# A change to a kernel

A Trainium2 kernel in raw Bass. Each change is traced through the code before it is run; then its result is given, and at the end why.

## The inputs

From the reference program:

~~~python
kernel_name = 'mk_adj_preln_d4_adj_r2_94daf9'
~~~

The reference program's inputs, by name, type and shape:

~~~text
x: float32 [32, 256, 512]
adj: float32 [256, 256]
L0_gnn_wq: float32 [256]
L0_gnn_wk: float32 [256]
L0_gnn_bm: float32 [256]
L1_gnn_W_lang: float32 [512, 512]
L1_gnn_W_grav: float32 [512, 512]
L1_gnn_W_V: float32 [512, 512]
L1_gnn_W_O: float32 [512, 512]
L1_gnn_gate_logit: float32 []
L1_gnn_log_sigma: float32 []
L2_gnn_bias: float32 [512]
L3_gnn_wq: float32 [256]
L3_gnn_wk: float32 [256]
L3_gnn_bm: float32 [256]
~~~

## The kernel

This version passes the check below. Parts that the changes do not touch are left out, as marked.

~~~python
from contextlib import ExitStack
import concourse.bass as bass
from concourse import mybir
F32 = mybir.dt.float32
F32R = mybir.dt.float32r
ALU = mybir.AluOpType
ACT = mybir.ActivationFunctionType
AX = mybir.AxisListType
P = 128
LN_EPS = 1e-5
NORM_EPS = 1e-8
SLOPE = 0.01
FIRST_LOOPED = 4
SMALL_LOADS = 10
def emit(nc, x, adj, wq0, wk0, bm0, w_lang, w_grav, w_v, w_o, gate, log_sigma, bias2, wq3, wk3, bm3, out):
    B, C, N = x.shape
    CT = C // P
    NT = N // P
    D = N
    DT = D // P
    YC = C + 2
# ... lines 22 to 25 left out
    with ctx:
# ... lines 27 to 34 left out
        ones = sb("ones", [P, P])
        ones_r = sb("ones_r", [P, P], F32R)
        wy = split("wy", [P, CT, YC])
        wk_rep = [split(f"wk_rep{a}", [P, CT, P]) for a in range(2)]
# ... lines 39 to 43 left out
        bias_row = sb("bias_row", [P, N])
        lang_t = split("lang_t", [P, DT, D])
# ... lines 46 to 50 left out
        inv_var = scal[:, 2:3]
        w_l = scal[:, 5:6]
        x_a = sb("x_a", [P, 2, CT, N])
        x_b = sb("x_b", [P, CT, N])
        norm = sb("norm", [P, CT, N])
        norm_1 = sb("norm_1", [P, CT, N])
        h_a = split("h_a", [P, CT, N])
        h_b = split("h_b", [P, CT, N])
# ... lines 59 to 63 left out
        q_col = sb("q_col", [P, 2, NT])
        q_max1 = sb("q_max1", [P, 2])
        q_max = sb("q_max", [P, 2])
# ... lines 67 to 69 left out
        u_row = sb("u_row", [P, N])
        v_row = sb("v_row", [P, N])
        e_full = sb("e_full", [P, NT, N])
        e_hl = [split(f"e{a}", [P, NT, N]) for a in range(2)]
        rec = sb("rec", [P, N])
# ... lines 75 to 79 left out
        k_t = [t[:, 0:CT, :] for t in z_g]
        diag_l = sb("diag_l", [P, CT, P])
        diag_g = sb("diag_g", [P, CT, P])
        diag_n = sb("diag_n", [P, CT, P])
# ... lines 84 to 86 left out
        adj_scaled = sb("adj_scaled", [P, CT, C])
        mix_l = sb("mix_l", [P, CT, C])
        mix_g = sb("mix_g", [P, CT, C])
# ... lines 90 to 93 left out
        room = [x_a[:, :, :, :].rearrange("p a t n -> p (a t) n"), o_buf[:, :, :, :].rearrange("p a t n -> p (a t) n")]
        adj_in = norm[:, 0, :].rearrange("p (t c) -> p t c", t=CT)
        w_o_t = e_full
        w2_full = mix_l
        ps_a = ps("ps_a", [P, 2, 512])
        ps_b = ps("ps_b", [P, 2, 512])
# ... lines 100 to 114 stand in the diff
        def one(name):
            return ctx.enter_context(nc.semaphore(name))
        def by_attention(name):
            return [one(f"{name}_{a}") for a in range(2)]
        def by_layer(name):
            return [one(f"{name}_{layer}") for layer in range(4)]
# ... lines 121 to 135 left out
        zl_done = one("zl_done")
        zg_done = one("zg_done")
        l2_done = one("l2_done")
# ... lines 139 to 143 left out
        grav_arg = one("grav_arg")
        grav_exp = one("grav_exp")
        adj_scale = one("adj_scale")
# ... lines 147 to 155 left out
        kt_hi = one("kt_hi")
        kt_lo = one("kt_lo")
        pv_hi = one("pv_hi")
        pv_lo = one("pv_lo")
# ... lines 160 to 162 left out
        zl_lo = one("zl_lo")
        zg_hi = one("zg_hi")
        zg_lo = one("zg_lo")
        x1_done = one("x1_done")
        x2_done = one("x2_done")
        x_bias = one("x_bias")
        x3_done = one("x3_done")
        x4_done = one("x4_done")
# ... lines 171 to 173 left out
        keys_done = by_attention("keys_done")
# ... lines 175 to 182 left out
        y_lo = by_attention("y_lo")
        row_clamped = by_attention("row_clamped")
# ... lines 185 to 192 left out
        log_sum = by_attention("log_sum")
        rec_done = by_attention("rec_done")
        o_scaled = by_attention("o_scaled")
# ... lines 196 to 200 left out
        norm_done = by_layer("norm_done")
        h_hi = by_layer("h_hi")
        h_lo = by_layer("h_lo")
# ... lines 204 to 213 left out
        def exists(e):
            return not isinstance(e, int) or 0 <= e < B
        def later(e):
            return not isinstance(e, int) or e > 0
        block = ctx.enter_context(nc.Block())
        @block.sync
        def _(sp):
            sp.dma_start(adj_in, adj.rearrange("(t p) c -> p t c", p=P)).then_inc(setup_load[0], 16)
            for a, (wq, wk, bm) in enumerate(((wq0, wk0, bm0), (wq3, wk3, bm3))):
                sp.dma_start(wqk_col[:, a, 0, :], wq.rearrange("(t p) -> p t", p=P), allow_slow_non_contiguous=True).then_inc(setup_load[0], 16)
                sp.dma_start(wqk_col[:, a, 1, :], wk.rearrange("(t p) -> p t", p=P), allow_slow_non_contiguous=True).then_inc(setup_load[0], 16)
                sp.dma_start(bm_col[:, a, :], bm.rearrange("(t p) -> p t", p=P), allow_slow_non_contiguous=True).then_inc(setup_load[0], 16)
            sp.dma_start(scal[:, 0:1], gate.partition_broadcast(P)).then_inc(setup_load[0], 16)
            sp.dma_start(scal[:, 1:2], log_sigma.partition_broadcast(P)).then_inc(setup_load[0], 16)
            sp.dma_start(bias_row[:, :], bias2.partition_broadcast(P)).then_inc(setup_load[0], 16)
            for n, w in enumerate((w_lang, w_grav, w_o, w_v)):
                if n >= 2:
                    sp.wait_ge(setup_pe, 1 + 2 * (n - 1))
                sp.dma_start(room[n % 2], w.rearrange("(t p) d -> p t d", p=P)).then_inc(setup_load[1 + n % 2], 16)
            def body(b, k, turn):
# ... lines 234 to 240 stand in the diff
                if exists(b - 2):
                    sp.wait_ge(x4_done, b - 1)
                    sp.dma_start(out_view[b - 2], o_buf[:, 1, :, :]).then_inc(stored, 16)
            steps(sp, body)
            sp.wait_ge(stored, 16 * B)
        @block.tensor
        def _(pe):
            def passes(out, left, right, start, stop):
                nc.tensor.matmul(out, left[0], right[0], start=start, stop=False, skip_group_check=True)
                nc.tensor.matmul(out, left[0], right[1], start=False, stop=False, skip_group_check=True)
                return nc.tensor.matmul(out, left[1], right[0], start=False, stop=stop, skip_group_check=True)
            def transposed(bank_pair, w, half):
# ... lines 253 to 257 left out
            def setup():
# ... lines 259 to 266 left out
                transposed(ps_a, room[0], 0).then_inc(setup_pe, 1)
                transposed(ps_b, room[0], 1).then_inc(setup_pe, 1)
                pe.wait_ge(setup_load[2], 16)
                transposed(ps_c, room[1], 0).then_inc(setup_pe, 1)
                pe.wait_ge(setup_lo, 2)
                transposed(ps_a, room[1], 1).then_inc(setup_pe, 1)
                pe.wait_ge(setup_load[1], 32)
                pe.wait_ge(setup_lo, 3)
                transposed(ps_b, room[0], 0).then_inc(setup_pe, 1)
                pe.wait_ge(setup_lo, 4)
                transposed(ps_c, room[0], 1).then_inc(setup_pe, 1)
# ... lines 278 to 280 left out
                for half, pair in ((0, ps_a), (1, ps_b)):
                    for q in range(2):
                        c = (2 * half + q) * P
                        for t in range(DT):
                            last = nc.tensor.matmul(pair[:, q, :], room[1][:, t, c:c + P], w_o_t[:, t, :],
                                                    start=(t == 0), stop=(t == DT - 1))
                    last.then_inc(setup_pe, 1)
            def project(a, e):
# ... lines 289 to 324 stand in the diff
                    for n in range(NT):
                        last = passes(ps_o[a][:, o, :], [v[:, n, o * P:(o + 1) * P] for v in y[a]],
                                      [v[:, n, :] for v in e_hl[a]], n == 0, n == NT - 1)
                last.then_inc(o_done[a], 1)
# ... lines 329 to 335 stand in the diff
                            last = passes(gram[:, n, :], [v[:, t, n * P:(n + 1) * P] for v in z],
                                          [v[:, t, :] for v in z], n == 0 and t == 0, t == DT - 1)
                last.then_inc(gram_done, 1)
            def gram_rows(e):
                pe.wait_ge(diags, e + 1)
                for n in range(CT):
                    last = nc.tensor.matmul(gram_g[:, n, :], ones[:, :], diag_g[:, :, :].rearrange("p t c -> p (t c)"),
# ... lines 343 to 367 stand in the diff
                    for t in range(CT):
                        last = passes(ps_b[:, n, :], [v[:, t, n * P:(n + 1) * P] for v in k_t],
                                      [v[:, t, :] for v in pv], t == 0, t == CT - 1)
                last.then_inc(kp_done, 1)
            def turn_h(e):
                pe.wait_ge(norm_done[1], e + 1)
                for t in range(DT):
                    for n in range(CT):
                        last = nc.tensor.transpose(ps_ht[:, t, n * P:(n + 1) * P], norm_1[:, n, t * P:(t + 1) * P],
                                                   ident[:, :])
                last.then_inc(ht_done, 1)
            def fixed(e):
                pe.wait_ge(h_lo[2], e + 1)
# ... lines 381 to 387 stand in the diff
                    for t in range(DT):
                        last = passes(target[:, o, :], [w[:, t, o * P:(o + 1) * P] for w in weight_t],
                                      [v[:, t, :] for v in h_t], o % 2 == 0 and t == 0, t == DT - 1)
                last.then_inc(done, 1)
            def body(b, k, turn):
                if exists(b):
# ... lines 394 to 419 stand in the diff
        def _(act):
            def setup():
                nc.scalar.preload_act_table_set("natural_log_exp_and_others")
                act.wait_ge(setup_load[0], SMALL_LOADS * 16)
                nc.scalar.activation(scal[:, 2:3], scal[:, 1:2], ACT.Exp, scale=-2.0)
                nc.scalar.activation(scal[:, 3:4], scal[:, 0:1], ACT.Exp, scale=-1.0)
                nc.scalar.copy(wqk[0][:, :, :, :], wqk_col[:, :, :, :]).then_inc(setup_scal, 1)
                act.wait_ge(setup_pe, 1)
                nc.scalar.copy(wy[0][:, :, 0:C], ps_6[:, :].rearrange("p (t c) -> p t c", t=CT)).then_inc(setup_hi, 1)
                for n in range(8):
                    act.wait_ge(setup_pe, n + 2)
                    rows = slice(2 * (n % 2), 2 * (n % 2) + 2)
                    target = (lang_t[0], grav_t[0], w_o_t, vo_t[0])[n // 2]
                    source = (ps_a, ps_b, ps_c, ps_a, ps_b, ps_c, ps_a, ps_b)[n]
                    nc.scalar.copy(target[:, rows, :], source[:, :, :]).then_inc(setup_hi, 1)
            def projected(a, e):
                act.wait_ge(q_read[a], e + 1)
# ... lines 437 to 443 stand in the diff
                    act.wait_ge(e_23[a], e)
                nc.scalar.activation(exp_q[:, a, :], q_sub[:, a, :], ACT.Exp)
                nc.scalar.activation(exp_sq[:, a, :], q_sub[:, a, :], ACT.Exp, scale=SLOPE).then_inc(exp_q_done[a], 1)
                act.wait_ge(row_clamped[a], e + 1)
                nc.scalar.activation(v_row[:, :], v_row[:, :], ACT.Exp, scale=SLOPE - 1.0)
                nc.scalar.activation(u_row[:, :], u_row[:, :], ACT.Exp, scale=1.0 - SLOPE).then_inc(row_exped[a], 1)
            def e_high(a, e):
                act.wait_ge(e_01[a], e + 1)
                nc.scalar.copy(e_hl[a][0][:, 0:2, :], e_full[:, 0:2, :]).then_inc(e_hi_01[a], 1)
                act.wait_ge(e_23[a], e + 1)
                nc.scalar.copy(e_hl[a][0][:, 2:4, :], e_full[:, 2:4, :]).then_inc(e_hi_23[a], 1)
            def inverse_sums(a, e):
                act.wait_ge(sums_done[a], e + 1)
                if a == 0 and later(e - 2):
                    act.wait_ge(o_scaled[1], e - 2)
                elif a == 0 and later(e):
                    act.wait_ge(o_scaled[0], e)
                if a == 1 and exists(e + 2):
# ... lines 462 to 468 stand in the diff
                act.wait_ge(o_scaled[a], e + 1)
                for o in range(CT):
                    last = nc.scalar.activation(o_buf[:, a, o, :], o_buf[:, a, o, :], ACT.Relu,
                                                bias=bm_col[:, a, o:o + 1])
                last.then_inc(o_relu[a], 1)
            def h_high(layer, e):
# ... lines 475 to 509 stand in the diff
                if exists(b):
                    act.wait_ge(ht_done, b + 1)
# ... lines 512 to 529 stand in the diff
        def _(dve):
            def low(out_lo, full, hi):
                return nc.vector.tensor_tensor(out_lo, full, hi.bitcast(F32), ALU.subtract)
            def setup():
                nc.vector.memset(eps_col[:, :], LN_EPS)
                nc.vector.memset(mhalf_col[:, :], -0.5)
                nc.vector.memset(ones[:, :], 1.0).then_inc(setup_dve, 1)
                dve.wait_ge(setup_dve, 1)
                nc.vector.tensor_copy(ones_r[:, :], ones[:, :]).then_inc(setup_const, 1)
                dve.wait_ge(setup_ident, 2)
                nc.vector.tensor_scalar(off_diag[:, :], ident[:, :], -1.0, 1.0, ALU.mult, ALU.add)
                dve.wait_ge(setup_scal, 1)
                low(wqk[1][:, :, :, :], wqk_col[:, :, :, :], wqk[0][:, :, :, :])
# ... lines 543 to 566 left out
                low(wy[1][:, :, 0:C], ps_6[:, :].rearrange("p (t c) -> p t c", t=CT), wy[0][:, :, 0:C]).then_inc(setup_lo, 1)
                for n in (0, 1, 2, 3, 6, 7):
# ... lines 569 to 572 left out
                    low(target[1][:, rows, :], source[:, :, :], target[0][:, rows, :]).then_inc(setup_lo, 1)
            def norm_stats(layer, e, x_in):
                for t in range(CT):
                    last = nc.vector.bn_stats(stats[:, layer, t, :], x_in[:, t, :])
                last.then_inc(stats_done[layer], 1)
                dve.wait_ge(stats_done[layer], e + 1)
                if later(e):
                    dve.wait_ge(norm_done[layer], e)
                dve.sem_inc(dve_go, 1)
                for t in range(CT):
                    last = nc.vector.bn_aggr(mean_var[:, layer, t, :], stats[:, layer, t, :])
                last.then_inc(mean_var_done[layer], 1)
            def normalise(layer, e, x_in):
                dve.wait_ge(rstd_done[layer], e + 1)
# ... lines 587 to 601 stand in the diff
                    last = nc.vector.tensor_scalar(target[:, t, :], x_in[:, t, :], mean_var[:, layer, t, 0:1],
                                                   rstd[:, layer, t:t + 1], ALU.subtract, ALU.mult)
# ... lines 604 to 610 stand in the diff
                                               ALU.max, ALU.subtract).then_inc(h_lo[layer], 1)
            def projected(a, e):
                dve.wait_ge(y_done[a], e + 1)
# ... lines 614 to 620 stand in the diff
                    dve.wait_ge(q_all[a], e)
# ... lines 622 to 628 stand in the diff
                    dve.wait_ge(exp_q_done[a], e)
                nc.vector.tensor_scalar(q_sub[:, a, :], q_col[:, a, :], q_max[:, a:a + 1], None,
# ... lines 631 to 646 stand in the diff
                dve.wait_ge(exp_q_done[a], e + 1)
                dve.wait_ge(row_exped[a], e + 1)
                other_rows_used(a, e, e_lo_01)
                other_rows_used(a, e, e_lo_23)
                for n in range(NT):
                    last = nc.vector.tensor_scalar(e_full[:, n, :], v_row[:, :], exp_sq[:, a, n:n + 1], None, ALU.mult)
                last.then_inc(e_v[a], 1)
                dve.wait_ge(e_v[a], e + 1)
                for n in range(NT):
                    last = nc.vector.scalar_tensor_tensor(e_full[:, n, :], u_row[:, :], exp_q[:, a, n:n + 1],
                                                          e_full[:, n, :], ALU.mult, ALU.max)
                    if n == 1:
                        last.then_inc(e_01[a], 1)
                last.then_inc(e_23[a], 1)
                dve.wait_ge(e_hi_01[a], e + 1)
                low(e_hl[a][1][:, 0:2, :], e_full[:, 0:2, :], e_hl[a][0][:, 0:2, :]).then_inc(e_lo_01[a], 1)
            def gram_diagonals(e):
                dve.wait_ge(gram_done, e + 1)
                if later(e):
                    dve.wait_ge(sq_added, e)
                    dve.wait_ge(norms2, e)
                eye = ident[:, :].unsqueeze(1).to_broadcast([P, CT, P])
                nc.vector.tensor_tensor(diag_l[:, :, :], diagonal_blocks(ps_b[:, 0, :]), eye, ALU.mult)
                nc.vector.scalar_tensor_tensor(diag_g[:, :, :], diagonal_blocks(ps_b[:, 1, :]), -0.5, eye,
                                               ALU.mult, ALU.mult).then_inc(diags, 1)
                dve.wait_ge(diags, e + 1)
                nc.vector.reduce_sum(norm2[:, :], diag_l[:, :, :], axis=AX.X)
                nc.vector.reduce_sum(half_sq[:, :], diag_g[:, :, :], axis=AX.X).then_inc(norms2, 1)
                dve.wait_ge(norms2, e + 1)
                nc.vector.tensor_scalar_max(norm2[:, :], norm2[:, :], NORM_EPS * NORM_EPS).then_inc(norm_clamped, 1)
            def mixing(e):
# ... lines 678 to 680 left out
                for t in range(CT):
                    last = nc.vector.tensor_scalar(diag_n[:, t, :], ident[:, :], inv_norm[:, t:t + 1], None, ALU.mult)
# ... lines 683 to 685 left out
                nc.vector.tensor_scalar(weight[:, 0:CT], inv_norm[:, :], w_l, None, ALU.mult).then_inc(weighted, 1)
# ... lines 687 to 689 left out
                for n in range(CT):
                    last = nc.vector.tensor_scalar(mix_g[:, n, :], gram_g[:, n, :], half_sq[:, n:n + 1], 0.0,
                                                   ALU.add, ALU.min)
                last.then_inc(grav_arg, 1)
                dve.wait_ge(norms_spread, e + 1)
# ... lines 695 to 701 stand in the diff
                    dve.wait_ge(deg_inv, e)
                for n in range(CT):
                    last = nc.vector.scalar_tensor_tensor(mix_l[:, n, :], gram_l[:, n, :], 0.0, adj_scaled[:, n, :],
                                                          ALU.max, ALU.mult, accum_out=degree[:, n:n + 1])
                last.then_inc(mixed_l, 1)
                dve.wait_ge(grav_exp, e + 1)
                for n in range(CT):
                    last = nc.vector.scalar_tensor_tensor(mix_g[:, n, :], mix_g[:, n, :], 1.0, adj_off[:, n, :],
                                                          ALU.mult, ALU.mult, accum_out=degree[:, CT + n:CT + n + 1])
                last.then_inc(mixed_g, 1)
                dve.wait_ge(mixed_g, e + 1)
                nc.vector.tensor_tensor(degree[:, 0:CT], degree[:, 0:CT], inv_norm[:, :], ALU.mult).then_inc(degrees, 1)
# ... lines 714 to 718 left out
                nc.vector.tensor_tensor(coef[:, :], degree_inv[:, :], weight[:, :], ALU.mult).then_inc(coefs, 1)
# ... lines 720 to 724 left out
                for n in range(CT):
                    last = nc.vector.scalar_tensor_tensor(mix_l[:, n, :], mix_l[:, n, :], coef[:, n:n + 1],
                                                          mix_g[:, n, :], ALU.mult, ALU.add)
                last.then_inc(k_done, 1)
            def scale_out(a, e):
                dve.wait_ge(rec_done[a], e + 1)
                dve.wait_ge(o_done[a], e + 1)
                if a == 0 and later(e):
                    dve.wait_ge(x1_done, e)
                if a == 1 and later(e):
                    dve.wait_ge(stored, 16 * e)
# ... lines 736 to 755 stand in the diff
                    nc.vector.tensor_tensor(x_now, x_now, o_buf[:, 0, :, :], ALU.add).then_inc(x1_done, 1)
# ... lines 757 to 774 stand in the diff
                                                   ps_c[:, :, :].rearrange("p q c -> p (q c)"), 0.0,
# ... lines 776 to 805 stand in the diff
        def _(pool):
            def setup():
# ... lines 808 to 813 left out
            def largest_query(a, e):
                pool.wait_ge(q_maxed[a], e + 1)
                if later(e):
                    pool.wait_ge(row_clamped[a], e)
                pool.sem_inc(pool_go, 1)
                nc.gpsimd.partition_all_reduce(q_max[:, a:a + 1], q_max1[:, a:a + 1], P, bass.bass_isa.ReduceOp.max).then_inc(q_all[a], 1)
            def e_low(a, e):
                pool.wait_ge(e_hi_23[a], e + 1)
                nc.gpsimd.tensor_tensor(e_hl[a][1][:, 2:4, :], e_full[:, 2:4, :], e_hl[a][0][:, 2:4, :].bitcast(F32),
                                        ALU.subtract).then_inc(e_lo_23[a], 1)
            def deviation(layer, e):
                pool.wait_ge(mean_var_done[layer], e + 1)
                if later(e):
                    pool.wait_ge(rstd_done[layer], e)
                nc.gpsimd.tensor_tensor(var_eps[:, layer, :], mean_var[:, layer, :, 1], eps_col[:, :],
                                        ALU.add).then_inc(var_eps_done[layer], 1)
                pool.wait_ge(var_eps_done[layer], e + 1)
                if later(e):
                    pool.wait_ge(norm_done[layer], e)
# ... lines 833 to 842 stand in the diff
                if exists(b - 1):
                    pool.wait_ge(norm_clamped, b)
# ... lines 845 to 863 stand in the diff
            steps(pool, body)
_INPUTS = ["x", "adj", "L0_gnn_wq", "L0_gnn_wk", "L0_gnn_bm", "L1_gnn_W_lang", "L1_gnn_W_grav", "L1_gnn_W_V",
# ... lines 866 to 882 left out
~~~

## The check

Each version is built for the chip and then run in the instruction-level simulator with its race detector on. The run must end, and the outputs must be finite and agree with the reference within bounds. A version can fail by a data race, a semaphore race, a deadlock, NaN or inf, wrong values, a read of memory that it has not written, or a refusal by the build. The simulator fills memory that was never written with NaN and refuses most reads of bytes that still belong to an earlier tile.

## Change 1, to the kernel above

~~~diff
--- before.py
+++ after.py
@@ -100,15 +100,16 @@
         ps_c = ps("ps_c", [P, 2, 512])
         ps_6 = ps("ps_6", [P, 512])
         ps_7 = ps("ps_7", [P, 512])
-        ps_y = [(ps_a, ps_c), (ps_c, ps_b)]
-        ps_row = [ps_7, ps_6]
+        ps_y = [ps_a, ps_c]
+        ps_keys = [ps_7, ps_6]
+        ps_sums = ps_6
         ps_o = [ps_c, ps_a]
-        ps_zl = ps_c[:, :, :].rearrange("p q (t c) -> p (q t) c", t=2)
-        ps_zg = ps_a[:, :, :].rearrange("p q (t c) -> p (q t) c", t=2)
-        ps_ht = ps_zl
+        ps_zl = ps_a[:, :, :].rearrange("p q (t c) -> p (q t) c", t=2)
+        ps_zg = ps_c[:, :, :].rearrange("p q (t c) -> p (q t) c", t=2)
+        ps_ht = ps_zg
         gram_l = ps_b[:, 0, :].rearrange("p (t c) -> p t c", t=CT)
         gram_g = ps_b[:, 1, :].rearrange("p (t c) -> p t c", t=CT)
-        ps_kt = ps_6[:, :].rearrange("p (t c) -> p t c", t=CT)
+        ps_kt = ps_7[:, :].rearrange("p (t c) -> p t c", t=CT)
         ps_setup = [ps_a, ps_b, ps_c]
         def diagonal_blocks(bank):
             return bank.rearrange("p (u w) -> p u w", w=P)[:, 0:4:3, :]
@@ -234,7 +235,8 @@
                 next_k, next_turn = (1, turn) if k == 0 else (0, turn + 1)
                 if exists(b + 1):
                     if later(b):
-                        sp.wait_ge(x3_done, b)
+                        sp.wait_ge(x_bias, b)
+                        sp.wait_ge(norm_done[2], b)
                     else:
                         sp.wait_ge(setup_pe, 7)
                     sp.dma_start(x_a[:, next_k, :, :], x_view[b + 1]).then_inc(loaded[next_k], 16)
@@ -289,36 +291,45 @@
                 h = (h_a, h_b)[a]
                 pe.wait_ge(h_lo[(0, 3)[a]], e + 1)
                 if a == 0 and later(e):
-                    pe.wait_ge(zg_lo, e)
-                if a == 0 and later(e - 1):
-                    pe.wait_ge(y_lo[1], e - 1)
-                if a == 1:
-                    pe.wait_ge(x3_done, e + 1)
+                    pe.wait_ge(zl_lo, e)
+                if a == 1 and exists(e + 2):
+                    pe.wait_ge(y_lo[0], e + 3)
+                elif a == 1 and exists(e + 1):
+                    pe.wait_ge(zg_lo, e + 2)
+                elif a == 1:
+                    pe.wait_ge(o_scaled[1], e)
                 for n in range(NT):
-                    if a == 1 and n == 0 and exists(e + 1):
-                        pe.wait_ge(zl_lo, e + 2)
+                    if a == 0 and n == 2 and later(e):
+                        pe.wait_ge(zg_lo, e)
                     for t in range(CT):
-                        last = passes(ps_y[a][n // 2][:, n % 2, 0:YC],
+                        last = passes(ps_y[n // 2][:, n % 2, 0:YC],
                                       [x[:, t, n * P:(n + 1) * P] for x in h], [w[:, t, :] for w in wy],
                                       t == 0, t == CT - 1)
                 last.then_inc(y_done[a], 1)
-                if a == 0 and later(e):
-                    pe.wait_ge(log_sum[0], e)
+                if a == 0 and later(e - 1):
+                    pe.wait_ge(kt_lo, e - 1)
                 if a == 1 and later(e):
                     pe.wait_ge(log_sum[1], e)
                 for t in range(CT):
-                    last = passes(ps_row[a][:, :], [w[:, t, :] for w in wk_rep[a]], [x[:, t, :] for x in h],
+                    last = passes(ps_keys[a][:, :], [w[:, t, :] for w in wk_rep[a]], [x[:, t, :] for x in h],
                                   t == 0, t == CT - 1)
                 last.then_inc(keys_done[a], 1)
             def attend(a, e):
                 pe.wait_ge(e_lo_01[a], e + 1)
                 pe.wait_ge(e_lo_23[a], e + 1)
                 pe.wait_ge(y_lo[a], e + 1)
+                if a == 0 and later(e - 1):
+                    pe.wait_ge(y_lo[1], e - 1)
+                    pe.wait_ge(row_clamped[1], e - 1)
+                elif a == 0 and later(e):
+                    pe.wait_ge(log_sum[0], e)
                 if a == 1 and exists(e + 1):
                     pe.wait_ge(pv_lo, e + 2)
+                if a == 1 and exists(e + 2):
+                    pe.wait_ge(log_sum[0], e + 3)
                 for n in range(NT):
                     for half in range(2):
-                        last = nc.tensor.matmul(ps_row[a][:, :], ones_r[:, :], e_hl[a][half][:, n, :],
+                        last = nc.tensor.matmul(ps_sums[:, :], ones_r[:, :], e_hl[a][half][:, n, :],
                                                 start=(n == 0 and half == 0), stop=(n == NT - 1 and half == 1))
                 last.then_inc(sums_done[a], 1)
                 for o in range(CT):
@@ -329,7 +340,7 @@
             def grams(e):
                 pe.wait_ge(zg_lo, e + 1)
                 if later(e):
-                    pe.wait_ge(y_lo[1], e)
+                    pe.wait_ge(x3_done, e)
                 for gram, z in ((gram_l, z_l), (gram_g, z_g)):
                     for n in range(CT):
                         for t in range(DT):
@@ -343,25 +354,30 @@
                                             start=False, stop=True, skip_group_check=True)
                 last.then_inc(sq_added, 1)
                 pe.wait_ge(norm_diag, e + 1)
-                if later(e):
-                    pe.wait_ge(row_clamped[1], e)
-                nc.tensor.matmul(ps_6[:, 0:C], ones[:, :], diag_n[:, :, :].rearrange("p t c -> p (t c)"),
+                if exists(e + 1):
+                    pe.wait_ge(row_clamped[0], e + 2)
+                elif later(e):
+                    pe.wait_ge(kt_lo, e)
+                nc.tensor.matmul(ps_7[:, 0:C], ones[:, :], diag_n[:, :, :].rearrange("p t c -> p (t c)"),
                                  start=True, stop=True).then_inc(norms_spread, 1)
             def values(e):
-                if exists(e + 1):
+                if later(e):
+                    pe.wait_ge(y_lo[1], e)
+                elif exists(e + 1):
                     pe.wait_ge(y_lo[0], e + 2)
                 for n in range(CT):
                     for t in range(DT):
                         last = passes(ps_a[:, n, :], [v[:, t, n * P:(n + 1) * P] for v in h_t],
                                       [w[:, t, :] for w in vo_t], t == 0, t == DT - 1)
                 last.then_inc(pv_done, 1)
-            def mix(e):
+            def turn_mixing(e):
                 pe.wait_ge(k_done, e + 1)
                 for t in range(CT):
                     for n in range(CT):
                         last = nc.tensor.transpose(ps_kt[:, t, n * P:(n + 1) * P], mix_l[:, n, t * P:(t + 1) * P],
                                                    ident[:, :])
                 last.then_inc(kt_done, 1)
+            def mix(e):
                 pe.wait_ge(kt_lo, e + 1)
                 pe.wait_ge(pv_lo, e + 1)
                 for n in range(CT):
@@ -381,7 +397,7 @@
                 for m in range(CT):
                     for n in range(CT):
                         last = passes(ps_b[:, m, :], [w[:, n, m * P:(m + 1) * P] for w in w2],
-                                      [v[:, n, :] for v in h_a], n == 0, n == CT - 1)
+                                      [v[:, n, :] for v in h_b], n == 0, n == CT - 1)
                 last.then_inc(l2_done, 1)
             def z_of(target, weight_t, done):
                 for o in range(DT):
@@ -394,26 +410,30 @@
                     project(0, b)
                 if exists(b - 1):
                     grams(b - 1)
+                if exists(b - 2):
+                    project(1, b - 2)
+                if exists(b - 1):
+                    gram_rows(b - 1)
                     values(b - 1)
-                    gram_rows(b - 1)
                 if exists(b):
                     attend(0, b)
                 if exists(b - 1):
+                    turn_mixing(b - 1)
+                if exists(b - 2):
+                    attend(1, b - 2)
+                if exists(b - 1):
                     mix(b - 1)
-                if exists(b - 2):
-                    attend(1, b - 2)
                 if exists(b):
                     turn_h(b)
-                if exists(b - 1):
-                    fixed(b - 1)
-                if exists(b):
                     pe.wait_ge(ht_lo, b + 1)
-                    z_of(ps_zl, lang_t, zl_done)
                     if later(b - 1):
                         pe.wait_ge(o_scaled[1], b - 1)
+                    elif later(b):
+                        pe.wait_ge(pv_lo, b)
+                    z_of(ps_zl, lang_t, zl_done)
                     z_of(ps_zg, grav_t, zg_done)
                 if exists(b - 1):
-                    project(1, b - 1)
+                    fixed(b - 1)
             setup()
             steps(pe, body)
         @block.scalar
@@ -437,7 +457,7 @@
                 if later(e):
                     act.wait_ge(o_done[a], e)
                 for g in range(2):
-                    last = nc.scalar.copy(y[a][0][:, 2 * g:2 * g + 2, :], ps_y[a][g][:, :, 0:C])
+                    last = nc.scalar.copy(y[a][0][:, 2 * g:2 * g + 2, :], ps_y[g][:, :, 0:C])
                 last.then_inc(y_hi[a], 1)
                 act.wait_ge(q_subbed[a], e + 1)
                 if later(e):
@@ -462,7 +482,7 @@
                     act.wait_ge(o_scaled[0], e + 3)
                 elif a == 1 and later(e):
                     act.wait_ge(o_scaled[1], e)
-                nc.scalar.activation(rec[:, :], ps_row[a][:, :], ACT.Ln).then_inc(log_sum[a], 1)
+                nc.scalar.activation(rec[:, :], ps_sums[:, :], ACT.Ln).then_inc(log_sum[a], 1)
                 act.wait_ge(log_sum[a], e + 1)
                 nc.scalar.activation(rec[:, :], rec[:, :], ACT.Exp, scale=-1.0).then_inc(rec_done[a], 1)
             def biased_relu(a, e):
@@ -475,35 +495,35 @@
                 act.wait_ge(norm_done[layer], e + 1)
                 if layer == 0 and later(e):
                     act.wait_ge(keys_done[0], e)
-                if layer == 0 and later(e - 1):
-                    act.wait_ge(l2_done, e - 1)
-                if layer == 2 and exists(e + 1):
-                    act.wait_ge(keys_done[0], e + 2)
-                if layer == 3 and later(e):
+                if layer == 2 and later(e):
                     act.wait_ge(keys_done[1], e)
-                h = h_b if layer == 3 else h_a
+                if layer == 3:
+                    act.wait_ge(l2_done, e + 1)
+                h = h_a if layer == 0 else h_b
                 nc.scalar.activation(h[0][:, :, :], norm[:, :, :], ACT.Relu).then_inc(h_hi[layer], 1)
             def body(b, k, turn):
+                if exists(b):
+                    projected(0, b)
+                if exists(b - 2):
+                    h_high(3, b - 2)
+                if exists(b):
+                    e_high(0, b)
                 if exists(b - 2):
                     projected(1, b - 2)
+                if exists(b - 1):
+                    act.wait_ge(grav_arg, b)
+                    nc.scalar.activation(mix_g[:, :, :], mix_g[:, :, :], ACT.Exp, scale=inv_var).then_inc(grav_exp, 1)
+                if exists(b - 2):
                     e_high(1, b - 2)
-                if exists(b):
-                    projected(0, b)
-                    e_high(0, b)
                 if exists(b - 1):
                     act.wait_ge(pv_done, b)
                     nc.scalar.copy(pv[0], ps_a[:, :, :]).then_inc(pv_hi, 1)
-                    act.wait_ge(grav_arg, b)
-                    nc.scalar.activation(mix_g[:, :, :], mix_g[:, :, :], ACT.Exp, scale=inv_var).then_inc(grav_exp, 1)
                 if exists(b):
                     inverse_sums(0, b)
+                    biased_relu(0, b)
                 if exists(b - 1):
                     act.wait_ge(kt_done, b)
                     nc.scalar.copy(k_t[0], ps_kt).then_inc(kt_hi, 1)
-                if exists(b):
-                    biased_relu(0, b)
-                if exists(b - 1):
-                    h_high(2, b - 1)
                 if exists(b - 2):
                     inverse_sums(1, b - 2)
                     biased_relu(1, b - 2)
@@ -512,18 +532,18 @@
                     if later(b):
                         act.wait_ge(pv_done, b)
                     nc.scalar.activation(h_t[0][:, :, :], ps_ht, ACT.Relu).then_inc(ht_hi, 1)
+                if exists(b - 1):
+                    h_high(2, b - 1)
                 if exists(b):
                     act.wait_ge(zl_done, b + 1)
                     if later(b):
                         act.wait_ge(kp_done, b)
                     nc.scalar.copy(z_l[0][:, :, :], ps_zl).then_inc(zl_hi, 1)
-                if exists(b - 1):
-                    h_high(3, b - 1)
+                if exists(b + 1):
+                    h_high(0, b + 1)
                 if exists(b):
                     act.wait_ge(zg_done, b + 1)
                     nc.scalar.copy(z_g[0][:, :, :], ps_zg).then_inc(zg_hi, 1)
-                if exists(b + 1):
-                    h_high(0, b + 1)
             setup()
             steps(act, body)
         @block.vector
@@ -587,15 +607,18 @@
                 target = norm_1 if layer == 1 else norm
                 if layer == 1 and later(e):
                     dve.wait_ge(ht_done, e)
-                if layer == 2:
-                    if exists(e + 1):
-                        dve.wait_ge(h_lo[0], e + 2)
-                    elif later(e):
-                        dve.wait_ge(h_lo[3], e)
-                if layer == 3:
-                    dve.wait_ge(h_lo[2], e + 1)
+                if layer == 3 and exists(e + 2):
+                    dve.wait_ge(h_lo[0], e + 3)
+                elif layer == 3 and exists(e + 1):
+                    dve.wait_ge(h_lo[2], e + 2)
+                elif layer == 3:
+                    dve.wait_ge(h_lo[3], e)
+                if layer == 2 and later(e):
+                    dve.wait_ge(h_lo[3], e)
+                elif layer == 2:
+                    dve.wait_ge(h_lo[0], e + 2)
                 if layer == 0 and later(e - 1):
-                    dve.wait_ge(h_lo[3], e - 1)
+                    dve.wait_ge(h_lo[2], e - 1)
                 elif layer == 0 and later(e):
                     dve.wait_ge(h_lo[0], e)
                 for t in range(CT):
@@ -604,7 +627,7 @@
                 last.then_inc(norm_done[layer], 1)
             def h_low(layer, e):
                 dve.wait_ge(h_hi[layer], e + 1)
-                h = h_b if layer == 3 else h_a
+                h = h_a if layer == 0 else h_b
                 nc.vector.scalar_tensor_tensor(h[1][:, :, :].rearrange("p t n -> p (t n)"),
                                                norm[:, :, :].rearrange("p t n -> p (t n)"), 0.0,
                                                h[0][:, :, :].bitcast(F32).rearrange("p t n -> p (t n)"),
@@ -614,7 +637,7 @@
                 if later(e):
                     dve.wait_ge(q_subbed[a], e)
                 for g in range(2):
-                    last = nc.vector.tensor_copy(q_col[:, a, 2 * g:2 * g + 2], ps_y[a][g][:, :, C + a])
+                    last = nc.vector.tensor_copy(q_col[:, a, 2 * g:2 * g + 2], ps_y[g][:, :, C + a])
                 last.then_inc(q_read[a], 1)
                 dve.wait_ge(q_read[a], e + 1)
                 if later(e):
@@ -622,7 +645,7 @@
                 nc.vector.reduce_max(q_max1[:, a:a + 1], q_col[:, a, :], axis=AX.X).then_inc(q_maxed[a], 1)
                 dve.wait_ge(y_hi[a], e + 1)
                 for g in range(2):
-                    last = low(y[a][1][:, 2 * g:2 * g + 2, :], ps_y[a][g][:, :, 0:C], y[a][0][:, 2 * g:2 * g + 2, :])
+                    last = low(y[a][1][:, 2 * g:2 * g + 2, :], ps_y[g][:, :, 0:C], y[a][0][:, 2 * g:2 * g + 2, :])
                 last.then_inc(y_lo[a], 1)
                 dve.wait_ge(q_all[a], e + 1)
                 if later(e):
@@ -631,16 +654,16 @@
                                         ALU.subtract).then_inc(q_subbed[a], 1)
                 dve.wait_ge(keys_done[a], e + 1)
                 other_rows_used(a, e, e_23)
-                nc.vector.tensor_scalar(v_row[:, :], ps_row[a][:, :], q_max[:, a:a + 1], 0.0, ALU.add, ALU.max)
-                nc.vector.tensor_scalar(u_row[:, :], ps_row[a][:, :], q_max[:, a:a + 1], 0.0, ALU.add,
+                nc.vector.tensor_scalar(v_row[:, :], ps_keys[a][:, :], q_max[:, a:a + 1], 0.0, ALU.add, ALU.max)
+                nc.vector.tensor_scalar(u_row[:, :], ps_keys[a][:, :], q_max[:, a:a + 1], 0.0, ALU.add,
                                         ALU.min).then_inc(row_clamped[a], 1)
             def other_rows_used(a, e, step):
-                if a == 1 and exists(e + 1):
-                    dve.wait_ge(step[0], e + 2)
+                if a == 1 and exists(e + 2):
+                    dve.wait_ge(step[0], e + 3)
                 elif a == 1 and later(e):
                     dve.wait_ge(step[1], e)
-                if a == 0 and later(e - 1):
-                    dve.wait_ge(step[1], e - 1)
+                if a == 0 and later(e - 2):
+                    dve.wait_ge(step[1], e - 2)
                 elif a == 0 and later(e):
                     dve.wait_ge(step[0], e)
             def exponentials(a, e):
@@ -695,7 +718,7 @@
                 if later(e):
                     dve.wait_ge(mixed_l, e)
                 nc.vector.tensor_tensor(adj_scaled[:, :, :], adj_off[:, :, :],
-                                        ps_6[:, 0:C].unsqueeze(1).to_broadcast([P, CT, C]), ALU.mult).then_inc(adj_scale, 1)
+                                        ps_7[:, 0:C].unsqueeze(1).to_broadcast([P, CT, C]), ALU.mult).then_inc(adj_scale, 1)
                 dve.wait_ge(adj_scale, e + 1)
                 if later(e):
                     dve.wait_ge(kt_done, e)
@@ -736,20 +759,31 @@
                 nc.vector.tensor_tensor(o_buf[:, a, :, :], ps_o[a][:, :, :],
                                         rec[:, :].unsqueeze(1).to_broadcast([P, CT, N]), ALU.mult).then_inc(o_scaled[a], 1)
             def body(b, k, turn):
-                x_now, x_last, x_next = x_a[:, k, :, :], x_a[:, 1 - k, :, :], x_a[:, 1 - k, :, :]
+                x_now, x_other = x_a[:, k, :, :], x_a[:, 1 - k, :, :]
+                if exists(b - 2):
+                    dve.wait_ge(l2_done, b - 1)
+                    dve.wait_ge(x_bias, b - 1)
+                    nc.vector.tensor_tensor(x_b[:, :, :], x_b[:, :, :], ps_b[:, :, :], ALU.add).then_inc(x3_done, 1)
+                    dve.wait_ge(x3_done, b - 1)
+                    norm_stats(3, b - 2, x_b)
+                if exists(b):
+                    projected(0, b)
+                if exists(b - 2):
+                    normalise(3, b - 2, x_b)
+                    h_low(3, b - 2)
+                if exists(b):
+                    exponentials(0, b)
+                if exists(b - 1):
+                    gram_diagonals(b - 1)
                 if exists(b - 2):
                     projected(1, b - 2)
+                if exists(b - 1):
+                    mixing(b - 1)
+                if exists(b - 2):
                     exponentials(1, b - 2)
-                if exists(b):
-                    projected(0, b)
-                    exponentials(0, b)
-                if exists(b - 1):
-                    gram_diagonals(b - 1)
+                if exists(b - 1):
                     dve.wait_ge(pv_hi, b)
                     low(pv[1], ps_a[:, :, :], pv[0]).then_inc(pv_lo, 1)
-                    mixing(b - 1)
-                    dve.wait_ge(kt_hi, b)
-                    low(k_t[1], ps_kt, k_t[0]).then_inc(kt_lo, 1)
                 if exists(b):
                     scale_out(0, b)
                     dve.wait_ge(o_relu[0], b + 1)
@@ -757,18 +791,15 @@
                     dve.wait_ge(x1_done, b + 1)
                     norm_stats(1, b, x_now)
                 if exists(b - 1):
+                    dve.wait_ge(kt_hi, b)
+                    low(k_t[1], ps_kt, k_t[0]).then_inc(kt_lo, 1)
+                if exists(b):
+                    normalise(1, b, x_now)
+                if exists(b - 2):
+                    scale_out(1, b - 2)
+                if exists(b - 1):
                     dve.wait_ge(kp_done, b)
-                    nc.vector.tensor_tensor(x_last, x_last, ps_b[:, :, :], ALU.add).then_inc(x2_done, 1)
-                    dve.wait_ge(x2_done, b)
-                    norm_stats(2, b - 1, x_last)
-                if exists(b):
-                    normalise(1, b, x_now)
-                if exists(b - 1):
-                    normalise(2, b - 1, x_last)
-                if exists(b - 2):
-                    scale_out(1, b - 2)
-                if exists(b - 1):
-                    h_low(2, b - 1)
+                    nc.vector.tensor_tensor(x_other, x_other, ps_b[:, :, :], ALU.add).then_inc(x2_done, 1)
                 if exists(b):
                     dve.wait_ge(ht_hi, b + 1)
                     nc.vector.scalar_tensor_tensor(h_t[1][:, :, :].rearrange("p t c -> p (t c)"),
@@ -776,30 +807,23 @@
                                                    h_t[0][:, :, :].bitcast(F32).rearrange("p t c -> p (t c)"),
                                                    ALU.max, ALU.subtract).then_inc(ht_lo, 1)
                 if exists(b - 1):
-                    dve.wait_ge(l2_done, b)
-                    dve.wait_ge(x_bias, b)
-                    if later(b - 1):
-                        dve.wait_ge(x4_done, b - 1)
-                    nc.vector.tensor_tensor(x_b[:, :, :], x_last, ps_b[:, :, :], ALU.add).then_inc(x3_done, 1)
-                    dve.wait_ge(x3_done, b)
-                    norm_stats(3, b - 1, x_b)
-                    normalise(3, b - 1, x_b)
+                    dve.wait_ge(x2_done, b)
+                    norm_stats(2, b - 1, x_other)
+                    normalise(2, b - 1, x_other)
+                    h_low(2, b - 1)
                 if exists(b + 1):
                     next_k, next_turn = (1, turn) if k == 0 else (0, turn + 1)
                     dve.wait_ge(loaded[next_k], 16 * next_turn + 16)
-                    norm_stats(0, b + 1, x_next)
+                    norm_stats(0, b + 1, x_other)
                 if exists(b):
                     dve.wait_ge(zl_hi, b + 1)
                     low(z_l[1][:, :, :], ps_zl, z_l[0][:, :, :]).then_inc(zl_lo, 1)
-                if exists(b - 1):
-                    h_low(3, b - 1)
                 if exists(b + 1):
-                    normalise(0, b + 1, x_next)
+                    normalise(0, b + 1, x_other)
+                    h_low(0, b + 1)
                 if exists(b):
                     dve.wait_ge(zg_hi, b + 1)
                     low(z_g[1][:, :, :], ps_zg, z_g[0][:, :, :]).then_inc(zg_lo, 1)
-                if exists(b + 1):
-                    h_low(0, b + 1)
             setup()
             steps(dve, body)
         @block.gpsimd
@@ -833,10 +857,8 @@
                 nc.gpsimd.tensor_tensor(rstd[:, layer, :], var_eps[:, layer, :], mhalf_col[:, :],
                                         ALU.pow).then_inc(rstd_done[layer], 1)
             def body(b, k, turn):
-                x_last = x_a[:, 1 - k, :, :]
-                if exists(b - 2):
-                    largest_query(1, b - 2)
-                    e_low(1, b - 2)
+                if exists(b - 2):
+                    deviation(3, b - 2)
                 if exists(b):
                     largest_query(0, b)
                     e_low(0, b)
@@ -845,19 +867,21 @@
                     if later(b - 1):
                         pool.wait_ge(degrees, b - 1)
                     nc.gpsimd.tensor_tensor(inv_norm[:, :], norm2[:, :], mhalf_col[:, :], ALU.pow).then_inc(norm_inv, 1)
+                if exists(b - 2):
+                    largest_query(1, b - 2)
+                    e_low(1, b - 2)
                 if exists(b):
                     deviation(1, b)
-                if exists(b - 1):
-                    deviation(2, b - 1)
-                    pool.wait_ge(norm_done[2], b)
-                    for t in range(CT):
-                        last = nc.gpsimd.tensor_tensor(x_last[:, t, :], x_last[:, t, :], bias_row[:, :], ALU.add)
-                    last.then_inc(x_bias, 1)
                 if exists(b - 2):
                     pool.wait_ge(o_relu[1], b - 1)
                     nc.gpsimd.tensor_tensor(o_buf[:, 1, :, :], o_buf[:, 1, :, :], x_b[:, :, :], ALU.add).then_inc(x4_done, 1)
                 if exists(b - 1):
-                    deviation(3, b - 1)
+                    deviation(2, b - 1)
+                    if later(b - 1):
+                        pool.wait_ge(x4_done, b - 1)
+                    for t in range(CT):
+                        last = nc.gpsimd.tensor_tensor(x_b[:, t, :], x_a[:, 1 - k, t, :], bias_row[:, :], ALU.add)
+                    last.then_inc(x_bias, 1)
                 if exists(b + 1):
                     deviation(0, b + 1)
             setup()
~~~

### Trace

1. The diff, hunk by hunk.
   - PSUM map: `ps_y` becomes ps_a/ps_c for both attentions, keys go to ps_7/ps_6, all sums to ps_6, zl to ps_a, zg and ht to ps_c, kt and the norm spread to ps_7.
   - SP: the x_a reload waits on `x_bias` and `norm_done[2]`.
   - PE: `project`, `attend`, `grams`, `gram_rows` and `values` get new waits. `turn_mixing` is split from `mix`, layer 3 of b-2 moves into body b, and l2 reads h_b.
   - ACT: new `h_high` waits and a new body order.
   - DVE: new `normalise` waits, new `other_rows_used` counts, ps_7 in mixing, and x3 moves to the top of the next body.
   - Pool: new order; `x_bias` now writes x_b from x_a.

2. Keys in ps_7. At b=5, `project(0, 5)` waits `kt_lo` >= 4, which is the kt of element 3, turned in body 4. `gram_rows(4)` then waits `row_clamped[0]` >= 6, the key read of element 5, before it overwrites ps_7. `turn_mixing(4)` waits `k_done` >= 5, which follows the `adj_scale` read on DVE. At b=1 no `kt_lo` wait is issued, but `attend(0, 0)` already waited on `e_lo_01[0]`, which comes after `row_clamped[0]`. The bank is ordered.

3. ps_6 holds keys 1 and both sums. `project(1, 3)` at b=5 waits `log_sum[1]` >= 3, the sums of element 2. `attend(0, 5)` waits `row_clamped[1]` >= 4, and `attend(1, 3)` waits `log_sum[0]` >= 6. Does b=2 lack a wait, since `later(0)` is false? The last user is then the sum of element 1. `turn_h(1)` waited `norm_done[1]` >= 2, which follows `scale_out(0, 1)`, which follows `rec_done[0]` and so `log_sum[0]`. That closes it.

4. ps_a and ps_c at b=5. `project(0, 5)` takes ps_a after `zl_lo` >= 5 and ps_c after `zg_lo` >= 5. `project(1, 3)` waits `y_lo[0]` >= 6. `values(4)` waits `y_lo[1]` >= 4. `attend(0, 5)` also waits `y_lo[1]` >= 4 before ps_c, and `attend(1, 3)` waits `pv_lo` >= 5 before ps_a. The zl products wait `o_scaled[1]` >= 4. Turning h into ps_c follows `norm_done[1]`, hence `scale_out(0, 5)`. zg follows `ht_lo`. No open overlap appears.

5. ps_b: `grams(4)` waits `x3_done` >= 4, element 3, the l2 result of body 4. `mix` follows `kt_lo`, which follows the mixing reads. `fixed` follows `h_lo[2]`, which follows the x2 read. Ordered.

6. x buffers. Pool writes x_b from `x_a[:, 1 - k, t, :]`. Is that after x2? `deviation(2, b - 1)` waits `mean_var_done[2]` >= b, after `x2_done`. The old x_b is consumed by x4 on Pool, and `x4_done` >= b-1 is waited. This wait counts. SP reloads only after `x_bias` >= b and `norm_done[2]` >= b. This closes.

7. h buffers. h_a now serves layer 0 only, guarded by `keys_done[0]` >= e. h_b alternates between layers 2 and 3: `keys_done[1]` >= e before layer 2, and `l2_done` >= e+1 before layer 3. Both match their last PE readers.

8. Row buffers: at b=5, attention 0 waits `step[1]` >= 3, element 2, run in body 4. Attention 1 for element 3 waits `step[0]` >= 6, run earlier in body 5. At b=B, attention 1 of element B-2 waits `step[1]` >= B-2, element B-3, run in body B-1. Correct.

9. Queue orders in a middle body. ACT's `grav_exp` needs `grav_arg` from DVE `mixing`. `mixing` follows DVE `projected(1, b - 2)`, whose `y_hi[1]` comes from ACT `projected(1, b - 2)`, placed before `grav_exp`. ACT `e_high(1)` then meets DVE `exponentials(1)`, and DVE reaches `pv_lo` only afterwards. Pool's layer-3 deviation comes first, matching DVE's opening `norm_stats(3, b - 2)`. No cycle in the middle.

10. The shared `norm` buffer. DVE's order in body b is layer 3 of b-2, layer 2 of b-1, layer 0 of b+1. In a middle body, b=5: `normalise(3, 3)` waits `h_lo[0]` >= 6, element 5, produced at the end of body 4. `normalise(2, 4)` waits `h_lo[3]` >= 4, element 3, just done. `normalise(0, 6)` waits `h_lo[2]` >= 4, element 3; this body's own `h_low(2, 4)` waited for ACT, so the buffer's ACT read for layer 2 is past.

11. The tail, b=B, so e=B-2 for layer 3. `exists(e + 2)` tests B and is false. `exists(e + 1)` tests B-1 and is true. The branch is `dve.wait_ge(h_lo[2], e + 2)`, that is `h_lo[2]` >= B. What is its value then? Its increment is `.then_inc(h_lo[layer], 1)`, once per element. Body 1 runs `h_low(2, 0)` and body B-1 runs `h_low(2, B-2)`, so the semaphore stands at B-1. The B-th increment is in `h_low(2, b - 1)` of body B, for element B-1.

12. Could that B-th increment come from elsewhere or earlier? `h_low` is issued only on DVE. In body B, DVE's text has `normalise(3, b - 2, x_b)` near the top and `h_low(2, b - 1)` after `scale_out(1, b - 2)` and the x2 add. DVE therefore blocks on an increment that only its own later instruction can give. With B=4: elements 0, 1, 2 give 3, the wait asks for 4, and the missing one is element 3's, behind the wait. The lines of `steps` are left out, but body B cannot run as a symbolic trip, since `exists(b)` would then issue element B.

13. Followed on: `h_high(3, B-2)` on ACT waits `norm_done[3]` >= B-1, PE's `project(1, B-2)` waits `h_lo[3]` >= B-1, and SP's final `stored` wait is never met. For e=B-1 the else branch asks `h_lo[3]` >= B-1, which is satisfiable, but DVE never gets there.

14. Weighing: the bank moves and the x_b rewrite close by their counts. The tail wait of layer 3 is unmet on every schedule for B >= 2, and no earlier race was found. The forecast is a hang of DVE in body B.

Verdict before the run: it deadlocks (chance of passing: 3 in 100).

### Result

The version deadlocked.

~~~text
DeadlockException: Deadlock detected!
simulate(): machine quiescent with 8 timeline(s) still parked — deadlock:
  Core 0: DVE waits for an instruction of its own.
  The program has branches, so an instruction said to be still to come may never run.
  Core 0: DVE is stuck at I-5108 (TensorScalarPtr, kernel.py:625): h_lo_2 (Sem226) is 31 and must be >= 32. DVE I-5212 (TensorScalarPtr, kernel.py:631) would add 1, but comes 67 instructions after this wait, on the same engine.
  Core 0: PL is stuck at I-5601 (EventSemaphore, just before kernel.py:869): norm_clamped (Sem120) is 31 and must be >= 32. DVE I-5121 (TensorScalarPtr, kernel.py:699) would add 1, but comes 8 instructions after I-5108, where DVE is stuck.
  Core 0: SP is stuck at I-136 (DMACopy, kernel.py:245): x4_done (Sem149) is 30 and must be >= 31. PL I-5610 (TensorTensor, kernel.py:877) would add 1, but comes 7 instructions after I-5601, where PL is stuck; 1 more instruction would add to it.
  Core 0: PE is stuck at I-2914 (EventSemaphore, just before kernel.py:251): h_lo_3 (Sem227) is 30 and must be >= 31. DVE I-5111 (TensorScalarPtr, kernel.py:631) would add 1, but comes 2 instructions after I-5108, where DVE is stuck; 1 more instruction would add to it.
  Core 0: ACT is stuck at I-3640 (EventSemaphore, just before kernel.py:503): norm_done_3 (Sem219) is 30 and must be >= 31. DVE I-5109 (TensorScalarPtr, kernel.py:625) would add 1, but comes 1 instruction after I-5108, where DVE is stuck; 1 more instruction would add to it.
~~~

## Trying a fix

Steps 11 and 12 found it: the message's `h_lo_2` at 31 and needed 32 is DVE's `h_lo[2]`, B=32, waited on before its own later `h_low(2, 31)`. The last `norm` user before either tail call is `h_low(2, e)`, count `e + 1`, so one branch serves both.

~~~diff
--- before.py
+++ after.py
@@ -610,8 +610,6 @@
                 if layer == 3 and exists(e + 2):
                     dve.wait_ge(h_lo[0], e + 3)
-                elif layer == 3 and exists(e + 1):
-                    dve.wait_ge(h_lo[2], e + 2)
                 elif layer == 3:
-                    dve.wait_ge(h_lo[3], e)
+                    dve.wait_ge(h_lo[2], e + 1)
                 if layer == 2 and later(e):
                     dve.wait_ge(h_lo[3], e)
~~~

For element 30 the wait now asks 31, given in body 31; for element 31 it asks 32, given in body 32. Both precede the layer 3 call, and middle trips keep the `h_lo[0]` branch. The recounted tail waits of `project`, `gram_rows`, `values` and `other_rows_used` are attainable. The remaining risk is a race in the reordered bodies that the hang hid, or one resting on left-out lines. Chance of passing: 84 in 100.

The patched version passed the check.

The run confirms that the merged branch clears the hang and that nothing it hid fails the check; the patched version was not run on a chip. The patch cures the fault and gives up no overlap that the change sought. It also replaces `dve.wait_ge(h_lo[3], e)` for the last element, a wait that could be met; no run tested that part alone. No other printed wait needs mending.

## Why change 1 failed

A wait cannot be met if its missing increment comes later on the same in-order engine. The rule follows from the engine's own program order. Before the change, layer 3 waited `h_lo[2]` >= e+1 in the same body, further down than `h_low(2, b - 1)`, so the increment always stood above the wait.

A chip run would be harmed too (not run): the Trainium skill's page on debugging hangs lists unsatisfiable semaphore waits as a cause.

The trace in hindsight. The forecast was right. Steps 11 and 12 decided it.

Step 10 is false where it says "`normalise(0, 6)` waits `h_lo[2]` >= 4, element 3": `e - 1` is 5, which is element 4, the layer 2 use of that same body. The slip did not touch the finding.

Step 12 inferred from the left-out `steps` that body B is not a symbolic trip; the result settles that the tail body runs and blocks. The closings of steps 2 to 8 are supported by the patched version, which differs only in the tail waits of layer 3.

To carry over. When a loop's stages are reordered, evaluate each `exists` branch in the tail bodies and check that every awaited count can be reached without an increment that stands after the wait on the same engine, or one on another engine that itself depends on something after the wait.
